# A change to a kernel

A Trainium2 kernel in raw Bass. Each change is traced through the code before it is run; then its result is given, and at the end why.

## The inputs

From the reference program:

~~~python
kernel_name = 'mk_lm_tower_d2_tok_ids512_r4_a0b03f'
~~~

The reference program's inputs, by name, type and shape:

~~~text
x: int32 [4, 512]
itok_BS_0_4999: int32 [4, 512]
fside_BS_numeric_value: float32 [4, 512]
mask_BS_i1_0: int32 [4, 512]
L0_tok_event_table: float32 [5000, 128]
L0_tok_value_table: float32 [1250, 128]
L0_tok_w1: float32 [1, 64]
L0_tok_b1: float32 [64]
L0_tok_w2: float32 [64, 128]
L0_tok_b2: float32 [128]
L0_attn_Wq: float32 [128, 128]
L0_attn_bq: float32 [128]
L0_attn_Wk: float32 [128, 128]
L0_attn_bk: float32 [128]
L0_attn_Wv: float32 [128, 128]
L0_attn_bv: float32 [128]
L0_attn_Wo: float32 [128, 128]
L0_attn_bo: float32 [128]
L0_ffn_Wq: float32 [128, 1024]
L0_ffn_bq: float32 [1024]
L0_ffn_keys: float32 [8, 2, 64, 64]
L0_ffn_w_down: float32 [4096, 128]
L0_ffn_w_up: float32 [4096, 128]
L1_attn_w_q: float32 [128, 512]
L1_attn_w_k: float32 [128, 512]
L1_attn_w_v: float32 [128, 512]
L1_attn_w_out: float32 [512, 128]
L1_attn_b_out: float32 [128]
L1_ffn_gate_weight: float32 [128, 16]
L1_ffn_w1: float32 [16, 128, 128]
L1_ffn_b1: float32 [16, 128]
L1_ffn_w2: float32 [16, 128, 128]
L1_ffn_b2: float32 [16, 128]
~~~

## The kernel

This version passes the check below. Parts that the changes do not touch are left out, as marked.

~~~python
import concourse.bass as bass
from concourse import mybir
from contextlib import ExitStack
def tower(nc, x_idx, val_idx, num_rows, mask_idx, event_table, value_table, tok_w1, tok_b1, tok_w2b2,
          a0_wqkv, a0_bqkv, a0_wo, a0_bo, pk_wqT, pk_bq, pk_keys, pk_down, pk_up,
          a1_wq, a1_wk, a1_wv, a1_wo, a1_bo, moe_gate, moe_w1, moe_b1, moe_w2, moe_b2, out):
    F32, F16, F32R = mybir.dt.float32, mybir.dt.float16, mybir.dt.float32r
    I32, U32, U16 = mybir.dt.int32, mybir.dt.uint32, mybir.dt.uint16
    ALU, ACT, AX = mybir.AluOpType, mybir.ActivationFunctionType, mybir.AxisListType
    ds = bass.ds
    P = 128
    B, S, D = 4, 512, 128
    TPB = S // P
    NT = B * TPB
    EPS = 1e-5
    HD = tok_w1.shape[0]
    H = 8
    UNITS = H * TPB
    DH0 = D // H
    AUG = 32
    HPG = P // AUG
    DH1 = 64
    NK, TOP = 64, 8
    HK = H * TOP
    NU, NV = 128, 32
    HALF = P // 2
    GT = 16
    GP = HALF // GT
    T2 = HALF // 2
    P_UNIT = 1024.0
    NG = NV // 4
    IG = 4
    NE, CAP = 16, S // 16 * 2
    EP = 32
    EMB = (0, 4, 5, 6)
    VD, VP = GP - 1, GP + 1
    LOGITS = (0, 1, 6)
    KEY_BANKS = (1, 2, 3, 0)
    FIRST_QKV = (4, 5, 6, 7)
    DRAIN_QKV = (4, 6, 0, 1)
    ET = (2, 3, 7)
    EARLY_GATHERS = 13
    KT_EARLY = 4
    GATED = 10
    with ExitStack() as ctx:
        def sb(name, shape, dt=F32):
            return ctx.enter_context(nc.sbuf_tensor(name, shape, dt))
        def sem(name):
            return ctx.enter_context(nc.semaphore(name))
        bank = [ctx.enter_context(nc.psum_tensor(f"bank{i}", [P, 512], F32))[:, :] for i in range(2)]
        quad = ctx.enter_context(nc.psum_tensor("quad", [P, 4, 512], F32))
        bank += [quad[:, i, :] for i in range(4)]
        bank += [ctx.enter_context(nc.psum_tensor(f"bank{i}", [P, 512], F32))[:, :] for i in (6, 7)]
# ... lines 54 to 59 left out
        def h_tile(t):
            return h[:, ds(t * D, D)]
# ... lines 62 to 66 left out
        xnT = sb("xnT", [P, S])
# ... lines 68 to 84 left out
        class Scope:
            def __init__(self):
                self.stack = ExitStack()
            def sb(self, name, shape, dt=F32):
                return self.stack.enter_context(nc.sbuf_tensor(name, shape, dt))
            def close(self):
                self.stack.close()
        class AttentionMemory:
            def __init__(self, n, sc, k_parts):
                self.qT = sc.sb(n + "_qT", [P, H, S], F32R)
                self.kT = sc.sb(n + "_kT", [P, k_parts, H, S], F32R)
                self.v = sc.sb(n + "_v", [P, TPB, H, P], F32R)
                self.eT = sc.sb(n + "_eT", [P, 2, 2, TPB, S], F32R)
                self.e = sc.sb(n + "_e", [P, 3, S])
                self.en = sc.sb(n + "_en", [P, 3, S])
                self.negmax = sc.sb(n + "_negmax", [P, 4])
                self.rowsum = sc.sb(n + "_rowsum", [P, 4])
                self.rrec = sc.sb(n + "_rrec", [P, 4])
# ... lines 103 to 159 left out
        def half(q):
            return slice(q * UNITS // 2, (q + 1) * UNITS // 2)
        def weigh_args(t, c, k, weights):
            tok = slice(c * GT + k * GT // 2, c * GT + (k + 1) * GT // 2)
            return (vals.rearrange("p v (q t) -> p v q t", q=2)[:, :, :, tok],
                    relu_in_t[:, t % 2].rearrange("p v (q t) -> p v q t", q=2)[:, :, :, tok],
                    weights.rearrange("p (t q v) -> p v q t", q=2, v=NV), ALU.mult)
        def xnT_tile(t):
            return xnT[:, (t % TPB) * P:(t % TPB + 1) * P]
        sD = Scope()
        mD = AttentionMemory("a1", sD, 2)
        oT1 = sD.sb("oT1", [P, H, S])
        wo1 = sD.sb("wo1", [P, H, D])
        wq1 = wd_t[:, 0:512]
        QP = H // 2
        NP1 = QP + H + TPB
        wk1 = wd_t[:, 1024:2048]
        wv1 = wd_t[:, 2048:2560]
        sD.close()
        sE = Scope()
        w1_flat = wu_t[:, 0:NE * P]
        w2_flat = wu_t[:, NE * P:NE * (P + D)]
        w1e = w1_flat.rearrange("p (e f) -> p e f", e=NE)
        w2e = w2_flat.rearrange("p (e f) -> p e f", e=NE)
        xnT_all = sE.sb("xnT_all", [P, B * S])
# ... lines 185 to 204 left out
            def __init__(self, n):
                self.var = sem(n + "_var_ready")
                self.rstd = sem(n + "_rstd_ready")
                self.xn = sem(n + "_xn_ready")
                self.ps = sem(n + "_xnT_in_psum")
                self.sb = sem(n + "_xnT_in_sbuf")
        lnB, lnC, lnD, lnE = LN("lnB"), LN("lnC"), LN("lnD"), LN("lnE")
# ... lines 212 to 227 left out
        a0, a1 = ATT("a0", mB, oT0, HPG, 1.0), ATT("a1", mD, oT1, 1, DH1 ** -0.5)
# ... lines 229 to 233 left out
        p1_ps, p1_hi, p1_lo = sem("proj1_in_psum"), sem("proj1_hi"), sem("proj1_lo")
# ... lines 235 to 289 left out
        def _(pool):
# ... lines 291 to 297 left out
            def gather(first, stop):
                for n in range(first, stop):
                    t, (rows, idx, table) = n // 2, ((ev_rows, idx_e, event_table), (vv_rows, idx_v, value_table))[n % 2]
                    nc.gpsimd.indirect_dma_start(
                        out=rows[:, t * D:(t + 1) * D], out_offset=None, in_=table,
                        in_offset=bass.IndirectOffsetOnAxis(ap=idx[:, t:t + 1].bitcast(U32), axis=0)).then_inc(gath[t // TPB], 16)
            pool.wait_ge(ld_idx, 32)
            gather(0, EARLY_GATHERS)
            def rstd_step(ln, i, n):
                pool.wait_ge(ln.var, i + 1)
                nc.gpsimd.tensor_tensor(rstd[:, 0:n], veps[:, 0:n], mhalf[:, 0:n], ALU.pow).then_inc(ln.rstd, 1)
# ... lines 309 to 334 left out
            def weigh_second(t):
                for n, (c, k, slot) in enumerate(((0, 0, 2), (0, 1, 0), (1, 1, 1), (2, 1, 0), (3, 1, 1))):
                    pool.wait_ge(g_cp, t * VP + n + 1)
                    if n == 0:
                        pool.wait_ge(relu_rdy, (t + 1) * NG)
                        pool.wait_ge(onehot, (t + 1) * GP)
                    nc.gpsimd.tensor_tensor(*weigh_args(t, c, k, g_sb[:, slot, :])).then_inc(vals_pool, 1)
            def split_p(t):
# ... lines 343 to 351 left out
                nc.gpsimd.tensor_tensor(uvp[:, 3], p32[:].unsqueeze(1).to_broadcast(both), uvp[:, 2],
                                        ALU.subtract).then_inc(p_split, 1)
            def normalise_xn(i):
                if i:
                    pool.wait_ge(lnC.ps, i * TPB)
                pool.drain()
                for j in range(TPB):
                    last = nc.gpsimd.tensor_scalar(xn[:, j, :], h_tile(i * TPB + j), mv[:, j, 0:1], rstd[:, j:j + 1],
                                                   ALU.subtract, ALU.mult)
                last.then_inc(lnC.xn, 1)
# ... lines 362 to 377 left out
        @block.scalar
        def _(act):
            def copy_xnT(ln, i, n=S, src=None, dst=None):
                act.wait_ge(ln.ps, i + 1)
                nc.scalar.copy(xnT[:, 0:n] if dst is None else dst,
                               bank[7][:, 0:n]).then_inc(ln.sb, 1)
            def attention(a, b, next_ln=None, n=None, dst=None, tail=None, early_ln=None):
                m = a.mem
                def exp(s):
                    act.wait_ge(a.mx, b * UNITS + s + 1)
                    if s >= 3:
                        act.wait_ge(a.nr, b * UNITS + s - 2)
                    nc.scalar.activation(m.e[:, s % 3, :], bank[LOGITS[s % 3]][:, :], ACT.Exp,
                                         bias=m.negmax[:, s % 4:s % 4 + 1],
                                         accum_out=m.rowsum[:, s % 4:s % 4 + 1]).then_inc(a.ex, 1)
                def expT_hi(s):
                    hd, j = s // TPB, s % TPB
                    act.wait_ge(a.tr, b * UNITS + s + 1)
                    if j == 0 and hd >= 2:
                        act.wait_ge(a.pv, b * UNITS + TPB * (hd - 1))
                    nc.scalar.copy(m.eT[:, hd % 2, 0, :, j * P:(j + 1) * P],
                                   bank[ET[s % 3]].rearrange("p (c n) -> p c n", c=TPB)).then_inc(a.hi, 1)
                def outT(g):
                    act.wait_ge(a.pv, b * UNITS + TPB * a.group * (g + 1))
                    nc.scalar.copy(a.oT[:, g, :], bank[4 + g % 2]).then_inc(a.ots, 1)
                for s in range(UNITS + 9):
                    if s == UNITS - 3 and early_ln is not None:
                        copy_xnT(early_ln, b + 1)
                    if s < UNITS:
                        exp(s)
                    if 0 <= s - 3 < UNITS:
                        expT_hi(s - 3)
                    done = s - 8
                    if done > 0 and done % (TPB * a.group) == 0:
                        outT(done // (TPB * a.group) - 1)
                    if s == UNITS + 4 and next_ln is not None:
                        copy_xnT(next_ln, b + 1 if n is None else n, dst=dst)
                    if tail is not None:
                        tail(s)
# ... lines 417 to 420 left out
            def copy_kT(b, n):
                act.wait_ge(augT_ps, b * 2 * H + n + 1)
                nc.scalar.copy(mB.kT[:, 0, n, :], bank[n % 4][:, :]).then_inc(augT_act, 1)
            def heads0(b):
                act.wait_ge(qkv_sb, b * TPB + TPB)
# ... lines 426 to 432 left out
                act.wait_ge(k_aug_rdy, b + 1)
                nc.scalar.copy(k_st[:, half(0), :, 0, :].bitcast(F32R), k_aug[:, half(0)].unsqueeze(2).to_broadcast(both)).then_inc(st_hi, 1)
                act.wait_ge(sig2, b + 1)
                nc.scalar.activation(st0[:, 2], st0[:, 1], ACT.Sqrt).then_inc(sigma, 1)
                nc.scalar.copy(k_st[:, half(1), :, 0, :].bitcast(F32R), k_aug[:, half(1)].unsqueeze(2).to_broadcast(both)).then_inc(st_hi, 1)
                nc.scalar.activation(table_out[:, 1:2], ones[0:1, 0:1], ACT.Exp)
                act.wait_ge(nf, b + 1)
# ... lines 440 to 443 left out
                for q in range(2):
                    nc.scalar.copy(q_st[:, half(q), 0:2, :].bitcast(F32R), q_aug[:, half(q)].unsqueeze(2).to_broadcast(both)).then_inc(st_hi, 1)
                for n in range(KT_EARLY, H):
                    copy_kT(b, n)
# ... lines 448 to 452 left out
                for n in range(0, H, 2):
                    act.wait_ge(augT_ps, b * 2 * H + H + n + 1)
                    nc.scalar.copy(mB.qT[:, n, :], bank[n % 4][:, :]).then_inc(augT_act, 1)
            act.wait_ge(consts, 1)
            copy_xnT(lnB, 0)
            for n in range(2):
                act.wait_ge(kw_ps, n + 1)
                nc.scalar.copy(keyw[:, n * 512:(n + 1) * 512], bank[KEY_BANKS[n]][:, :]).then_inc(kw_sb, 1)
            act.wait_ge(kb_zero, 1)
            for n in range(2):
                act.wait_ge(kw_ps, n + 3)
                nc.scalar.copy(keyb[0:1, n * 512:(n + 1) * 512], bank[KEY_BANKS[2 + n]][0:1, :]).then_inc(kw_sb, 1)
            heads0(0)
            with act.Fori(0, B - 1) as b:
                attention(a0, b, early_ln=lnB)
                heads0(b + 1)
            def copy_xnT_tile(t):
                copy_xnT(lnC, t, P, dst=xnT_tile(t))
            def copy_scores(t):
                if t >= 2:
                    act.wait_ge(idx_rdy, t - 1)
                for q in range(2):
                    act.wait_ge(sc_ps, t * 2 + q + 1)
                    nc.scalar.copy(sc[:, t % 2, 4 * q:4 * q + 4].rearrange("p h a n -> p (h a n)"),
                                   bank[q][:, :]).then_inc(sc_sb, 1)
            def relu_inner(t, first, last):
                if first == 0 and t >= 2:
                    act.wait_ge(vals_rdy, (t - 1) * VD)
                    act.wait_ge(vals_pool, (t - 1) * VP)
                for g in range(first, last):
                    act.wait_ge(in_ps, t * NG + g + 1)
                    nc.scalar.activation(relu_in_t[:, t % 2, IG * g:IG * g + IG, :],
                                         bank[g % 2][:, :].rearrange("p (v t) -> p v t", v=IG),
                                         ACT.Relu, scale=1.0 / P_UNIT).then_inc(relu_rdy, 1)
            def expand_indices(t):
                act.wait_ge(idx_rdy, t + 1)
                if t:
                    act.wait_ge(ij_rdy, t)
                for s in range(2):
                    each = i8[:, :, s, :].rearrange("p h a -> p a h").unsqueeze(3).to_broadcast([P, TOP, H, TOP])
                    if s:
                        last = nc.scalar.activation(i8e[:, s], each, ACT.Identity, bias=middle[:, 0:1])
                    else:
                        nc.scalar.mul(i8e[:, s], each, 2.0)
                last.then_inc(i8e_rdy, 1)
            def softmax_exp(t):
                act.wait_ge(best, t + 1)
                nc.scalar.activation(pe_[:], pe_[:], ACT.Exp).then_inc(pexp, 1)
# ... lines 501 to 511 left out
            def copy_weights(t, first, last):
                for c in range(first, last):
                    act.wait_ge(g_ps, t * GP + c + 1)
                    if c == 0:
                        nc.scalar.copy(g_sb[:, 2, :], quad[:, 0, :]).then_inc(g_cp, 1)
                    if c >= 2:
                        act.wait_ge(vals_pool, t * VP + c)
                    nc.scalar.copy(g_sb[:, c % 2, :], quad[:, 2 * (c % 2) + 1, :]).then_inc(g_cp, 1)
            def first_scores(s):
                if s == UNITS + 4:
                    copy_xnT_tile(0)
                if s == UNITS + 6:
                    copy_scores(0)
# ... lines 525 to 548 left out
                if t + 1 < NT:
                    relu_inner(t + 1, 3, 4)
                if t + 2 < NT:
                    expand_indices(t + 2)
                if t + 1 < NT:
                    relu_inner(t + 1, 4, NG)
            def heads1(b):
                for n in range(NP1):
                    act.wait_ge(p1_ps, b * NP1 + n + 1)
                    src = bank[n % 4][:, :]
                    if n < QP:
                        nc.scalar.mul(mD.qT[0:DH1, 2 * n, :], src[0:DH1, :], a1.scale)
                        nc.scalar.mul(mD.qT[DH1:P, 2 * n + 1, :], src[DH1:P, :], a1.scale).then_inc(p1_hi, 1)
                    elif n < QP + H:
                        nc.scalar.copy(mD.kT[:, 0, n - QP, :], src).then_inc(p1_hi, 1)
                    else:
                        nc.scalar.copy(mD.v[:, n - QP - H, :, 0:DH1],
                                       src.rearrange("p (h d) -> p h d", h=H)).then_inc(p1_hi, 1)
            copy_xnT(lnD, 0)
            heads1(0)
            with act.Fori(0, B - 1) as b:
                attention(a1, b, lnD)
                heads1(b + 1)
            attention(a1, B - 1, lnE, 0, xnT_all[:, 0:S])
            for b in range(1, B):
                copy_xnT(lnE, b, dst=xnT_all[:, b * S:(b + 1) * S])
            act.wait_ge(lg_exp_in, 1)
            nc.scalar.activation(logit, logit, ACT.Exp).then_inc(lg_exp, 1)
            def gelu(b, e):
                act.wait_ge(hid_ps, b * NE + e + 1)
                if isinstance(b, int) and b == 0 and e < 2:
                    pass
                else:
                    act.wait_ge(y_ps, b * NE + e - 1)
                nc.scalar.activation(hidT[:, e % 2, :], bank[e % 2][:, :], ACT.Gelu_apprx_tanh,
                                     bias=b1e[:, e:e + 1]).then_inc(hid_sb, 1)
            def keep_y0(e):
                act.wait_ge(y_ps, e + 1)
                nc.scalar.copy(y0[:, e, :], bank[2 + e % 2]).then_inc(y0_sb, 1)
            gelu(0, 0)
            act.wait_ge(affT_ps, 1)
            nc.scalar.copy(affT, bank[7][:, :]).then_inc(affT_sb, 1)
            for e in range(1, NE):
                gelu(0, e)
                keep_y0(e - 1)
                if e == GATED + 1:
                    act.wait_ge(gN_ps, 1)
                    nc.scalar.copy(gN, bank[6][:, :]).then_inc(gN_rdy, 1)
            keep_y0(NE - 1)
            with act.Fori(1, B) as b:
# ... lines 599 to 601 left out
        def _(dve):
            V = nc.vector
            def ln_stats(ln, first, n):
                for j in range(n):
                    V.bn_stats(stats[:, j, :], h_tile(first + j))
                dve.drain()
                for j in range(n):
                    V.bn_aggr(mv[:, j, :], stats[:, j, :])
                dve.drain()
                V.tensor_scalar(veps[:, 0:n], mv[:, 0:n, 1], EPS, None, ALU.add).then_inc(ln.var, 1)
            def ln_scale(ln, i, first, n):
                if ln is lnE and i:
                    dve.wait_ge(ln.ps, i)
                dve.wait_ge(ln.rstd, i + 1)
                for j in range(n):
                    last = V.tensor_scalar(xn[:, j, :], h_tile(first + j), mv[:, j, 0:1], rstd[:, j:j + 1],
                                           ALU.subtract, ALU.mult)
                last.then_inc(ln.xn, 1)
            def layer_norm(ln, i, first, n):
                ln_stats(ln, first, n)
                ln_scale(ln, i, first, n)
            def attention(a, b, next_ln=None, n=None, early_ln=None, drained=None):
                m = a.mem
                n = b + 1 if n is None else n
                def rowmax(s):
                    dve.wait_ge(a.qk, b * UNITS + s + 1)
                    V.tensor_reduce(m.negmax[:, s % 4:s % 4 + 1], bank[LOGITS[s % 3]][:, :], AX.X, ALU.max,
                                    negate=True).then_inc(a.mx, 1)
                def invert(s):
                    dve.wait_ge(a.ex, b * UNITS + s + 1)
                    if s >= 4:
                        dve.wait_ge(a.nr, b * UNITS + s - 3)
                    V.reciprocal(m.rrec[:, s % 4:s % 4 + 1], m.rowsum[:, s % 4:s % 4 + 1]).then_inc(a.rc, 1)
                def expT_lo(s):
                    hd, j = s // TPB, s % TPB
                    dve.wait_ge(a.hi, b * UNITS + s + 1)
                    part = m.eT[:, hd % 2, :, :, j * P:(j + 1) * P]
                    V.tensor_tensor(part[:, 1], bank[ET[s % 3]].rearrange("p (c n) -> p c n", c=TPB),
                                    part[:, 0].bitcast(F32), ALU.subtract).then_inc(a.lo, 1)
                for s in range(UNITS + 4):
                    if s < UNITS:
                        rowmax(s)
                    if 0 <= s - 1 < UNITS:
                        invert(s - 1)
                    if drained is not None:
                        drained(s)
                    if 0 <= s - 4 < UNITS:
                        expT_lo(s - 4)
                    if s == UNITS - 8 and early_ln is not None:
                        ln_stats(early_ln, n * TPB, TPB)
                    if s == UNITS - 5 and early_ln is not None:
                        ln_scale(early_ln, n, n * TPB, TPB)
                    if s == UNITS and next_ln is not None:
                        ln_stats(next_ln, n * TPB, TPB)
                    if s == UNITS + 2 and next_ln is not None:
                        ln_scale(next_ln, n, n * TPB, TPB)
            def residual(a, b):
                dve.wait_ge(a.proj, b + 1)
                V.tensor_tensor(h[:, ds(b * S, S)], h[:, ds(b * S, S)], bank[6], ALU.add).then_inc(a.add, 1)
            V.memset(tanhT[HD:HD + 1, :], 1.0).then_inc(tanh_done, 1)
            V.memset(keyb[:].bitcast(F32), 0.0).then_inc(kb_zero, 1)
            V.memset(q_aug[:], 0.0)
            V.memset(k_aug[:], 0.0)
            V.memset(mB.v[:].bitcast(F32), 0.0).then_inc(v_zero, 1)
            dve.drain()
# ... lines 667 to 670 left out
            def embed_numbers(b):
                dve.wait_ge(emb_ps, b + 1)
                V.tensor_tensor(h[:, b * S:(b + 1) * S].rearrange("p (j d) -> p j d", j=TPB),
                                bank[EMB[b]][:, :].rearrange("p (j d) -> p j d", j=TPB),
                                mask_f[:, b * TPB:(b + 1) * TPB].unsqueeze(2).to_broadcast([P, TPB, D]),
                                ALU.mult).then_inc(emb_masked, 1)
            def embed(b):
                span = slice(b * S, (b + 1) * S)
                dve.wait_ge(gath[b], 16 * 2 * TPB)
                V.tensor_tensor(ev_rows[:, span], ev_rows[:, span], vv_rows[:, span], ALU.add)
                dve.drain()
                V.tensor_tensor(h[:, span], h[:, span], ev_rows[:, span], ALU.add).then_inc(h_ready, 1)
                dve.drain()
            def add_bias(b, j, banks):
                dve.wait_ge(qkv_ps, b * TPB + j + 1)
                V.tensor_tensor(qkv0[:, j, :], bank[banks[j]][:, 0:3 * D], bqkv0[:], ALU.add).then_inc(qkv_sb, 1)
            def heads0(b, before=None):
                def wide(s):
                    return st0[:, s].unsqueeze(3).to_broadcast([P, TPB, H, DH0])
# ... lines 690 to 697 left out
                dve.wait_ge(squares, 3 * b + 1)
                V.tensor_reduce(ka[:, :, :, DH0], k2, AX.X, ALU.add).then_inc(k_aug_rdy, 1)
                dve.drain()
                V.tensor_tensor(dev, q4, wide(0), ALU.subtract).then_inc(dev_rdy, 1)
                dve.drain()
                V.tensor_reduce(st0[:, 3], dev, AX.X, ALU.add, apply_absolute_value=True)
                dve.wait_ge(squares, 3 * b + 2)
                V.tensor_reduce(st0[:, 1], dev2, AX.X, ALU.add)
                dve.drain()
                V.tensor_scalar(st0[:, 1], st0[:, 1], 1.0 / DH0, EPS, ALU.mult, ALU.add).then_inc(sig2, 1)
                dve.wait_ge(squares, 3 * b + 3)
                V.tensor_reduce(st0[:, 8], q2, AX.X, ALU.add)
                def k_low(q):
                    dve.wait_ge(st_hi, 4 * b + q + 1)
                    V.tensor_tensor(k_st[:, half(q), :, 1, :].bitcast(F32R), k_aug[:, half(q)].unsqueeze(2).to_broadcast(both),
                                    k_st[:, half(q), :, 0, :], ALU.subtract).then_inc(st_lo, 1)
                k_low(0)
                dve.wait_ge(sigma, b + 1)
# ... lines 716 to 749 left out
            def keyb_low():
                for n in range(2):
                    dve.wait_ge(kw_sb, n + 3)
                    cols = slice(n * 512, (n + 1) * 512)
                    V.tensor_tensor(keyb[32:33, cols], bank[KEY_BANKS[2 + n]][0:1, :], keyb[0:1, cols].bitcast(F32),
                                    ALU.subtract).then_inc(kb_lo, 1)
# ... lines 756 to 765 left out
            def biases(b):
                def at(s):
                    if s in (UNITS, UNITS + 1):
                        for j in range(2 * (s - UNITS), 2 * (s - UNITS) + 2):
                            add_bias(b, j, DRAIN_QKV)
                return at
# ... lines 772 to 775 left out
            def half_max(t):
                dve.wait_ge(sc_sb, 2 * t + 2)
                for n in range(2 * H):
                    last = V.max(m8[:, n // 2, n % 2, :], sc[:, t % 2, n // 2, n % 2, :])
                last.then_inc(m8_rdy, 1)
            def half_index(t, first, stop):
                if first == 0:
                    dve.wait_ge(m8_rdy, t + 1)
                    if t:
                        dve.wait_ge(i8e_rdy, t)
                for n in range(first, stop):
                    last = V.max_index(i8[:, n // 2, n % 2, :], m8[:, n // 2, n % 2, :], sc[:, t % 2, n // 2, n % 2, :])
                if stop == 2 * H:
                    last.then_inc(idx_rdy, 1)
            def pair_scores():
                V.tensor_tensor(pair_s[:], m8[:, :, 0, :].unsqueeze(3).to_broadcast([P, H, TOP, TOP]),
                                m8[:, :, 1, :].unsqueeze(2).to_broadcast([P, H, TOP, TOP]), ALU.add).then_inc(pair_rdy, 1)
            def pair_max(t):
                dve.wait_ge(pair_rdy, t + 1)
                for n in range(H):
                    last = V.max(b8[:, n, :], pair_s[:, n].rearrange("p a b -> p (a b)"))
                last.then_inc(b8_rdy, 1)
            def pair_index(t):
                dve.wait_ge(b8_rdy, t + 1)
                if t:
                    dve.wait_ge(p_done, t)
                V.tensor_tensor(pe_[:], b8[:], b8[:, :, 0:1].to_broadcast([P, H, TOP]),
                                ALU.subtract).then_inc(best, 1)
                for n in range(H):
                    last = V.max_index(bi[:, n, :], b8[:, n, :], pair_s[:, n].rearrange("p a b -> p (a b)"))
                last.then_inc(bi_rdy, 1)
            def positions(t):
                flat = bi[:].rearrange("p h k -> p (h k)")
                dve.wait_ge(bi_rdy, t + 1)
                V.tensor_scalar(bab[:, 1], flat, TOP - 1, None, ALU.bitwise_and)
                V.tensor_scalar(bab[:, 0], flat, 3, None, ALU.logical_shift_right).then_inc(bab_rdy, 1)
                dve.wait_ge(pexp, t + 1)
                V.tensor_reduce(pz[:, 0], pe_[:], AX.X, ALU.add).then_inc(z_sum, 1)
# ... lines 814 to 848 left out
            def token_pairs(row, n, values):
                return row.rearrange("p (t a) -> p t a", a=2).unsqueeze(2).to_broadcast([P, n, values, 2])
            def one_v_half(t, q):
                n = T2 // 2
                span = slice(q * n, (q + 1) * n)
                dve.wait_ge(uvpT_sb, t + 1)
                V.tensor_tensor(one_v[:, span], iota_v[:].unsqueeze(1).to_broadcast([P, n, NV, 2]),
                                token_pairs(uv[:, t % 2, 1, q * HALF // 2:(q + 1) * HALF // 2], n, NV),
                                ALU.is_equal).then_inc(one_v_rdy, 1)
# ... lines 858 to 868 left out
            def weigh(t, c):
                dve.wait_ge(g_ps, t * GP + c + 1)
                if c == 1:
                    dve.wait_ge(relu_rdy, (t + 1) * NG)
                V.tensor_tensor(*weigh_args(t, c, 0, quad[:, 2 * (c % 2), :])).then_inc(vals_rdy, 1)
            def ffn_residual(t):
                dve.wait_ge(ffn_ps, t + 1)
                V.tensor_tensor(h_tile(t), h_tile(t), bank[6][:, 0:D], ALU.add).then_inc(ffn_add, 1)
            dve.wait_ge(consts, 2)
            for t in range(2):
# ... lines 879 to 913 left out
                    weigh(t, 3)
                    if t + 1 < NT:
                        one_v_half(t + 1, 0)
                        one_v_half(t + 1, 1)
            ffn_residual(NT - 1)
            dve.drain()
            def heads1(b, before=None):
                for n in range(NP1):
                    if n == QP + H and before is not None:
                        residual(a1, before)
                    dve.wait_ge(p1_hi, b * NP1 + n + 1)
                    src = bank[n % 4][:, :]
                    if n < QP:
                        V.scalar_tensor_tensor(mD.qT[DH1:P, 2 * n, :], src[0:DH1, :], a1.scale,
                                               mD.qT[0:DH1, 2 * n, :].bitcast(F32), ALU.mult, ALU.subtract)
                        V.scalar_tensor_tensor(mD.qT[0:DH1, 2 * n + 1, :], src[DH1:P, :], a1.scale,
                                               mD.qT[DH1:P, 2 * n + 1, :].bitcast(F32),
                                               ALU.mult, ALU.subtract).then_inc(p1_lo, 1)
                    elif n < QP + H:
                        V.tensor_tensor(mD.kT[:, 1, n - QP, :], src, mD.kT[:, 0, n - QP, :].bitcast(F32),
                                        ALU.subtract).then_inc(p1_lo, 1)
                    else:
                        part = mD.v[:, n - QP - H, :, :]
                        V.tensor_tensor(part[:, :, DH1:P], src.rearrange("p (h d) -> p h d", h=H),
                                        part[:, :, 0:DH1].bitcast(F32), ALU.subtract).then_inc(p1_lo, 1)
            layer_norm(lnD, 0, 0, TPB)
            heads1(0)
            with dve.Fori(0, B - 1) as b:
                attention(a1, b, lnD)
                heads1(b + 1, b)
            attention(a1, B - 1, lnE, 0)
            layer_norm(lnE, 1, TPB, TPB)
            layer_norm(lnE, 2, 2 * TPB, TPB)
            residual(a1, B - 1)
            dve.drain()
            layer_norm(lnE, B - 1, (B - 1) * TPB, TPB)
            V.memset(aff, 0.0)
# ... lines 951 to 956 left out
            V.tensor_tensor(l3, l3, rmax[:, 0].unsqueeze(2).to_broadcast([P, NT, NE]),
                            ALU.subtract).then_inc(lg_exp_in, 1)
            dve.wait_ge(lg_exp, 1)
            V.tensor_reduce(rmax[:, 0], l3, AX.X, ALU.add)
# ... lines 961 to 976 left out
            for b in range(B):
                dve.wait_ge(b2_ps, b + 1)
                V.tensor_tensor(h[:, b * S:(b + 1) * S], h[:, b * S:(b + 1) * S], bank[4 + b % 2],
                                ALU.add).then_inc(y_add, 1)
            dve.drain()
            def add_y0(e):
                for j in range(TPB):
                    last = V.scalar_tensor_tensor(h[:, j * D:(j + 1) * D], y0[:, e, j * D:(j + 1) * D],
                                                  gN[:, j * P + e:j * P + e + 1], h[:, j * D:(j + 1) * D],
                                                  ALU.mult, ALU.add)
                return last
# ... lines 988 to 1010 left out
        def _(pe):
            mm, tp = nc.tensor.matmul, nc.tensor.transpose
            def transpose_xn(ln, i, n=TPB):
                pe.wait_ge(ln.xn, i + 1)
                for j in range(n):
                    last = tp(bank[7][:, j * P:(j + 1) * P], xn[:, j, :], ident[:])
                last.then_inc(ln.ps, 1)
            def attention(a, b, logits, next_ln=None, n=None, tail=None, early_ln=None, drained=None):
                m = a.mem
                def expT(s):
                    pe.wait_ge(a.nr, b * UNITS + s + 1)
                    if s >= 3:
                        pe.wait_ge(a.lo, b * UNITS + s - 2)
                    if early_ln is not None and s == UNITS - 6:
                        pe.wait_ge(early_ln.sb, b + 2)
                    for c in range(TPB):
                        last = tp(bank[ET[s % 3]][:, c * P:(c + 1) * P], m.en[:, s % 3, c * P:(c + 1) * P], ident[:])
                    last.then_inc(a.tr, 1)
                def pv(s):
                    hd, c = s // TPB, s % TPB
                    g = hd // a.group
                    if c == 0:
                        pe.wait_ge(a.lo, b * UNITS + TPB * (hd + 1))
                    if s % (TPB * a.group) == 0 and g >= 2:
                        pe.wait_ge(a.ots, b * a.groups + g - 1)
                    for part in range(2):
                        last = mm(bank[4 + g % 2], m.v[:, c, hd, :], m.eT[:, hd % 2, part, c, :],
                                  start=(hd % a.group == 0 and c == 0 and part == 0),
                                  stop=(hd % a.group == a.group - 1 and c == TPB - 1 and part == 1))
                    last.then_inc(a.pv, 1)
                for s in range(UNITS + 8):
                    if s < UNITS:
                        if s >= 3:
                            pe.wait_ge(a.ex, b * UNITS + s - 2)
                        logits(s)
                    if drained is not None:
                        drained(s)
                    if 0 <= s - 3 < UNITS:
                        expT(s - 3)
                    if s >= 8:
                        pv(s - 8)
                    if s == UNITS - 4 and early_ln is not None:
                        pe.wait_ge(a.lo, b * UNITS + UNITS - 8)
                        transpose_xn(early_ln, b + 1)
                    if s == UNITS + 3 and next_ln is not None:
                        pe.wait_ge(a.lo, b * UNITS + UNITS - 2)
                        transpose_xn(next_ln, b + 1 if n is None else n)
                    if tail is not None:
                        tail(s)
            def project(a, b, wo, bo, beside=None):
                pe.wait_ge(a.ots, b * a.groups + a.groups)
                for j in range(TPB):
                    dst = bank[6][:, j * D:(j + 1) * D]
                    for g in range(a.groups):
                        mm(dst, a.oT[:, g, j * P:(j + 1) * P], wo(g), start=(g == 0), stop=False)
                    last = mm(dst, ones[0:1, :], bo, start=False, stop=True)
                    if j == TPB - 1:
                        last.then_inc(a.proj, 1)
                    elif beside is not None:
                        beside(j)
# ... lines 1071 to 1090 left out
            def logits0(s):
                hd, j = s // TPB, s % TPB
                mm(bank[LOGITS[s % 3]][:, :], mB.qT[:, hd, j * P:(j + 1) * P], mB.kT[:, 0, hd, :],
                   start=True, stop=True).then_inc(a0.qk, 1)
            def project0(b):
                project(a0, b, lambda g: wo0[:, g, :], bo0[:])
            def qkv_product(j, banks):
                mm(bank[banks[j]][:, 0:3 * D], xnT[:, j * P:(j + 1) * P], wqkv0[:], start=True, stop=True).then_inc(qkv_ps, 1)
            def qkv_products(b):
                def at(s):
                    if s == UNITS - 1:
                        pe.wait_ge(lnB.sb, b + 2)
                        qkv_product(0, DRAIN_QKV)
                    if s == UNITS:
                        pe.wait_ge(a0.ex, b * UNITS + UNITS - 2)
                        qkv_product(1, DRAIN_QKV)
                    if s == UNITS + 1:
                        for j in (2, 3):
                            pe.wait_ge(a0.ex, b * UNITS + UNITS + j - 3)
                            qkv_product(j, DRAIN_QKV)
                return at
            def heads0(b, before=None):
                if before is None:
                    pe.wait_ge(lnB.sb, b + 1)
# ... lines 1115 to 1121 left out
                for n in range(2 * H):
# ... lines 1123 to 1127 left out
                    if n >= 4:
                        if n - 4 < H or n % 2 == 0:
                            pe.wait_ge(augT_act, b * 12 + (n - 3 if n - 4 < H else H + (n - 4 - H) // 2 + 1))
                        else:
                            pe.wait_ge(augT_dve, b * 4 + (n - 4 - H) // 2 + 1)
# ... lines 1133 to 1146 left out
            def transpose_tile(t):
                pe.wait_ge(lnC.xn, t // TPB + 1)
                if t >= 2:
                    pe.wait_ge(uvpT_sb, max(min(t - 1, 2), t - 2))
                tp(bank[7][:, 0:P], xn[:, t % TPB, :], ident[:]).then_inc(lnC.ps, 1)
            def score_products(t, inner_done):
                pe.wait_ge(lnC.sb, t + 1)
                if inner_done:
                    pe.wait_ge(relu_rdy, inner_done * NG)
                elif t:
                    pe.wait_ge(sc_sb, 2 * t)
                for q in range(2):
                    span = slice(q * 512, (q + 1) * 512)
                    mm(bank[q][:, :], xnT_tile(t), keyw[:, span], start=True, stop=False)
                    mm(bank[q][:, :], ones_r[:], keyb[:, span], start=False, stop=True).then_inc(sc_ps, 1)
            def scores(t, inner_done):
                transpose_tile(t)
                score_products(t, inner_done)
            def first_scores(s):
                if s == UNITS + 3:
                    pe.wait_ge(a0.lo, B * UNITS - 2)
                    transpose_tile(0)
                if s == UNITS + 5:
                    pe.wait_ge(a0.ex, B * UNITS)
                    score_products(0, 0)
# ... lines 1172 to 1175 left out
            def transpose_uvp(t):
                pe.wait_ge(uv_rdy, t + 1)
                pe.wait_ge(p_split, t + 1)
                if t:
                    pe.wait_ge(uvpT_sb, t)
                for n in range(4):
                    last = tp(uvpT16[:, n], uvp[:, n].rearrange("p q k -> p (q k)"), ident16[:])
                last.then_inc(uvpT_ps, 1)
            def inner(t, newest):
                for g in range(NG):
                    if newest is not None and g < 2:
                        pe.wait_ge(sc_sb, newest * 2 + g + 1)
                    else:
                        pe.wait_ge(relu_rdy, t * NG + g - 1)
                    for q in range(IG):
                        last = mm(bank[g % 2][:, q * P:(q + 1) * P], wd[:, IG * g + q, :], xnT_tile(t),
                                  start=True, stop=True)
                    last.then_inc(in_ps, 1)
# ... lines 1194 to 1212 left out
            def combine(t):
                pe.wait_ge(vals_rdy, (t + 1) * VD)
                pe.wait_ge(vals_pool, (t + 1) * VP)
                if t:
                    pe.wait_ge(ffn_add, t)
                for v in range(NV):
                    last = mm(bank[6][:, 0:D], vals[:, v, :], wu[:, v, :], start=(v == 0), stop=(v == NV - 1))
                last.then_inc(ffn_ps, 1)
# ... lines 1221 to 1235 left out
            pe.wait_ge(ld_a1, 64)
            def logits1(s):
                hd, j = s // TPB, s % TPB
                for part in range(2):
                    last = mm(bank[LOGITS[s % 3]][:, :], mD.qT[:, hd, j * P:(j + 1) * P], mD.kT[:, part, hd, :],
                              start=(part == 0), stop=(part == 1))
                last.then_inc(a1.qk, 1)
            def project1(b, beside=None):
                pe.wait_ge(ld_wo1, 16)
                project(a1, b, lambda g: wo1[:, g, :], bo1[:], beside)
            def heads1(b, before=None):
                pe.wait_ge(lnD.sb, b + 1)
                for n in range(NP1):
                    if n == QP + H and before is not None:
                        project1(before)
                    if n >= 4:
                        pe.wait_ge(p1_lo, b * NP1 + n - 3)
                    if n < QP + H:
                        w = wq1[:, n * P:(n + 1) * P] if n < QP else wk1[:, (n - QP) * P:(n - QP + 1) * P]
                        last = mm(bank[n % 4][:, :], w, xnT[:], start=True, stop=True)
                    else:
                        j = n - QP - H
                        last = mm(bank[n % 4][:, :], xnT[:, j * P:(j + 1) * P], wv1, start=True, stop=True)
                    last.then_inc(p1_ps, 1)
                pe.wait_ge(p1_lo, (b + 1) * NP1)
            transpose_xn(lnD, 0)
            heads1(0)
            with pe.Fori(0, B - 1) as b:
                attention(a1, b, logits1, lnD)
                heads1(b + 1, b)
            def transpose_early(j):
                if j in (0, 2):
                    b = 1 + j // 2
                    pe.wait_ge(lnE.sb, b)
                    transpose_xn(lnE, b)
            attention(a1, B - 1, logits1, lnE, 0)
            project1(B - 1, transpose_early)
            def gate(b):
                pe.wait_ge(lnE.sb, b + 1)
                for j in range(TPB):
                    last = mm(bank[6][:, (j * B + b) * NE:(j * B + b + 1) * NE],
                              xnT_all[:, b * S + j * P:b * S + (j + 1) * P], gate_w[:], start=True, stop=True)
                last.then_inc(lg_ps, 1)
            pe.wait_ge(ld_moe, 80)
            pe.wait_ge(a1.add, B)
            gate(0)
            gate(1)
            pe.wait_ge(lnE.sb, B - 1)
            transpose_xn(lnE, B - 1)
            gate(2)
            gate(3)
            def up(b, e):
                if not (isinstance(b, int) and b == 0 and e < 2):
                    pe.wait_ge(hid_sb, b * NE + e - 1)
                mm(bank[e % 2][:, :], w1e[:, e, :], xnT_all[:, ds(b * S, S)], start=True, stop=True).then_inc(hid_ps, 1)
            def down(b, e):
                pe.wait_ge(hid_sb, b * NE + e + 1)
                for j in range(TPB):
                    last = mm(bank[2 + e % 2][:, j * D:(j + 1) * D], hidT[:, e % 2, j * P:(j + 1) * P], w2e[:, e, :],
                              start=True, stop=True)
                last.then_inc(y_ps, 1)
            def b2_term(b):
                if b >= 2:
                    pe.wait_ge(y_add, b - 1)
                for j in range(TPB):
                    last = mm(bank[4 + b % 2][:, j * D:(j + 1) * D], gT[b * EP:(b + 1) * EP, j * P:(j + 1) * P],
                              b2e[b * EP:(b + 1) * EP, :], start=True, stop=True)
                last.then_inc(b2_ps, 1)
# ... lines 1304 to 1329 left out
_OUT = ((4, 512, 128), "float32")
def kernel(**inputs):
# ... lines 1332 to 1335 left out
    P, H, NK = 128, 8, 64
    c = np.ascontiguousarray
    def twice(w):
        return c(np.broadcast_to(w.reshape(P, 8, 1, 64), (P, 8, 2, 64))).reshape(P, 1024)
    def by_distance(w):
        w = w.reshape(64, 2, 32, P)
        return c(np.stack([w[:, 0, ::-1], w[:, 1]], 1)).reshape(P, 32, P)
# ... lines 1343 to 1381 left out
    aps = {k: nc.dram_tensor("in_" + k, a.shape, mybir.dt.from_np(a.dtype), kind="ExternalInput").ap()
           for k, a in arrays.items()}
    out = nc.dram_tensor("out_0", _OUT[0], mybir.dt.float32, kind="ExternalOutput").ap()
# ... lines 1385 to 1388 left out
~~~

## The check

Each version is built for the chip and then run in the instruction-level simulator with its race detector on. The run must end, and the outputs must be finite and agree with the reference within bounds. A version can fail by a data race, a semaphore race, a deadlock, NaN or inf, wrong values, a read of memory that it has not written, or a refusal by the build. The simulator fills memory that was never written with NaN and refuses most reads of bytes that still belong to an earlier tile. The race detector takes semaphore waits and drains, with what follows from them, as order. Queue order serves between TensorE's matmuls and transposes, except in the row-tile case below; on another engine it does not order a compute instruction's write after an earlier compute instruction's read, whatever the distance. It also counts as data races, when nothing orders them, two engines on one PSUM bank and 32-partition quadrant, reads included; two matmuls from different row tiles of one tiling mode into one bank and quadrant; and two Pool instructions in which different Q7 cores both read or both write the same 16 partitions, the cores being counted from each operand's start partition. A wait on an engine's compute instruction covers its earlier compute instructions. Most reads of SBUF or PSUM bytes last written under another tensor's name are refused, padding included.

## Change 1, to the kernel above

~~~diff
--- before.py
+++ after.py
@@ -172,7 +172,9 @@
         wo1 = sD.sb("wo1", [P, H, D])
         wq1 = wd_t[:, 0:512]
         QP = H // 2
-        NP1 = QP + H + TPB
+        NQK = QP + H
+        NP1 = NQK + TPB
+        V_BANK = (7, 2, 3, 4)
         wk1 = wd_t[:, 1024:2048]
         wv1 = wd_t[:, 2048:2560]
         sD.close()
@@ -381,7 +383,7 @@
                 act.wait_ge(ln.ps, i + 1)
                 nc.scalar.copy(xnT[:, 0:n] if dst is None else dst,
                                bank[7][:, 0:n]).then_inc(ln.sb, 1)
-            def attention(a, b, next_ln=None, n=None, dst=None, tail=None, early_ln=None):
+            def attention(a, b, next_ln=None, n=None, dst=None, tail=None, early_ln=None, filled=None):
                 m = a.mem
                 def exp(s):
                     act.wait_ge(a.mx, b * UNITS + s + 1)
@@ -405,6 +407,8 @@
                         copy_xnT(early_ln, b + 1)
                     if s < UNITS:
                         exp(s)
+                    if filled is not None:
+                        filled(s)
                     if 0 <= s - 3 < UNITS:
                         expT_hi(s - 3)
                     done = s - 8
@@ -552,24 +556,35 @@
                     expand_indices(t + 2)
                 if t + 1 < NT:
                     relu_inner(t + 1, 4, NG)
+            def values1(b, j):
+                act.wait_ge(p1_ps, b * NP1 + NQK + j + 1)
+                nc.scalar.copy(mD.v[:, j, :, 0:DH1],
+                               bank[V_BANK[j]].rearrange("p (h d) -> p h d", h=H)).then_inc(p1_hi, 1)
             def heads1(b):
-                for n in range(NP1):
+                for n in range(NQK):
                     act.wait_ge(p1_ps, b * NP1 + n + 1)
                     src = bank[n % 4][:, :]
                     if n < QP:
                         nc.scalar.mul(mD.qT[0:DH1, 2 * n, :], src[0:DH1, :], a1.scale)
                         nc.scalar.mul(mD.qT[DH1:P, 2 * n + 1, :], src[DH1:P, :], a1.scale).then_inc(p1_hi, 1)
-                    elif n < QP + H:
+                    else:
                         nc.scalar.copy(mD.kT[:, 0, n - QP, :], src).then_inc(p1_hi, 1)
-                    else:
-                        nc.scalar.copy(mD.v[:, n - QP - H, :, 0:DH1],
-                                       src.rearrange("p (h d) -> p h d", h=H)).then_inc(p1_hi, 1)
+                values1(b, 0)
+                values1(b, 1)
+            def values_late(b):
+                def at(s):
+                    if s == 1:
+                        values1(b, 2)
+                        values1(b, 3)
+                return at
             copy_xnT(lnD, 0)
             heads1(0)
-            with act.Fori(0, B - 1) as b:
-                attention(a1, b, lnD)
+            attention(a1, 0, lnD, filled=values_late(0))
+            heads1(1)
+            with act.Fori(1, B - 1) as b:
+                attention(a1, b, lnD, filled=values_late(b))
                 heads1(b + 1)
-            attention(a1, B - 1, lnE, 0, xnT_all[:, 0:S])
+            attention(a1, B - 1, lnE, 0, xnT_all[:, 0:S], filled=values_late(B - 1))
             for b in range(1, B):
                 copy_xnT(lnE, b, dst=xnT_all[:, b * S:(b + 1) * S])
             act.wait_ge(lg_exp_in, 1)
@@ -620,7 +635,7 @@
             def layer_norm(ln, i, first, n):
                 ln_stats(ln, first, n)
                 ln_scale(ln, i, first, n)
-            def attention(a, b, next_ln=None, n=None, early_ln=None, drained=None):
+            def attention(a, b, next_ln=None, n=None, early_ln=None, drained=None, filled=None):
                 m = a.mem
                 n = b + 1 if n is None else n
                 def rowmax(s):
@@ -645,6 +660,8 @@
                         invert(s - 1)
                     if drained is not None:
                         drained(s)
+                    if filled is not None:
+                        filled(s)
                     if 0 <= s - 4 < UNITS:
                         expT_lo(s - 4)
                     if s == UNITS - 8 and early_ln is not None:
@@ -657,7 +674,7 @@
                         ln_scale(next_ln, n, n * TPB, TPB)
             def residual(a, b):
                 dve.wait_ge(a.proj, b + 1)
-                V.tensor_tensor(h[:, ds(b * S, S)], h[:, ds(b * S, S)], bank[6], ALU.add).then_inc(a.add, 1)
+                V.tensor_tensor(h[:, ds(b * S, S)], h[:, ds(b * S, S)], bank[6 if a is a0 else 5], ALU.add).then_inc(a.add, 1)
             V.memset(tanhT[HD:HD + 1, :], 1.0).then_inc(tanh_done, 1)
             V.memset(keyb[:].bitcast(F32), 0.0).then_inc(kb_zero, 1)
             V.memset(q_aug[:], 0.0)
@@ -917,10 +934,20 @@
                         one_v_half(t + 1, 1)
             ffn_residual(NT - 1)
             dve.drain()
-            def heads1(b, before=None):
-                for n in range(NP1):
-                    if n == QP + H and before is not None:
+            def values1(b, j):
+                dve.wait_ge(p1_hi, b * NP1 + NQK + j + 1)
+                part = mD.v[:, j, :, :]
+                V.tensor_tensor(part[:, :, DH1:P], bank[V_BANK[j]].rearrange("p (h d) -> p h d", h=H),
+                                part[:, :, 0:DH1].bitcast(F32), ALU.subtract).then_inc(p1_lo, 1)
+            def values_late(b, before=None):
+                def at(s):
+                    if s < 3:
+                        values1(b, s + 1)
+                    if s == 3 and before is not None:
                         residual(a1, before)
+                return at
+            def heads1(b):
+                for n in range(NQK):
                     dve.wait_ge(p1_hi, b * NP1 + n + 1)
                     src = bank[n % 4][:, :]
                     if n < QP:
@@ -929,19 +956,18 @@
                         V.scalar_tensor_tensor(mD.qT[0:DH1, 2 * n + 1, :], src[DH1:P, :], a1.scale,
                                                mD.qT[DH1:P, 2 * n + 1, :].bitcast(F32),
                                                ALU.mult, ALU.subtract).then_inc(p1_lo, 1)
-                    elif n < QP + H:
+                    else:
                         V.tensor_tensor(mD.kT[:, 1, n - QP, :], src, mD.kT[:, 0, n - QP, :].bitcast(F32),
                                         ALU.subtract).then_inc(p1_lo, 1)
-                    else:
-                        part = mD.v[:, n - QP - H, :, :]
-                        V.tensor_tensor(part[:, :, DH1:P], src.rearrange("p (h d) -> p h d", h=H),
-                                        part[:, :, 0:DH1].bitcast(F32), ALU.subtract).then_inc(p1_lo, 1)
+                values1(b, 0)
             layer_norm(lnD, 0, 0, TPB)
             heads1(0)
-            with dve.Fori(0, B - 1) as b:
-                attention(a1, b, lnD)
-                heads1(b + 1, b)
-            attention(a1, B - 1, lnE, 0)
+            attention(a1, 0, lnD, filled=values_late(0))
+            heads1(1)
+            with dve.Fori(1, B - 1) as b:
+                attention(a1, b, lnD, filled=values_late(b, b - 1))
+                heads1(b + 1)
+            attention(a1, B - 1, lnE, 0, filled=values_late(B - 1, B - 2))
             layer_norm(lnE, 1, TPB, TPB)
             layer_norm(lnE, 2, 2 * TPB, TPB)
             residual(a1, B - 1)
@@ -1015,7 +1041,7 @@
                 for j in range(n):
                     last = tp(bank[7][:, j * P:(j + 1) * P], xn[:, j, :], ident[:])
                 last.then_inc(ln.ps, 1)
-            def attention(a, b, logits, next_ln=None, n=None, tail=None, early_ln=None, drained=None):
+            def attention(a, b, logits, next_ln=None, n=None, tail=None, early_ln=None, drained=None, begun=0):
                 m = a.mem
                 def expT(s):
                     pe.wait_ge(a.nr, b * UNITS + s + 1)
@@ -1039,7 +1065,7 @@
                                   stop=(hd % a.group == a.group - 1 and c == TPB - 1 and part == 1))
                     last.then_inc(a.pv, 1)
                 for s in range(UNITS + 8):
-                    if s < UNITS:
+                    if begun <= s < UNITS:
                         if s >= 3:
                             pe.wait_ge(a.ex, b * UNITS + s - 2)
                         logits(s)
@@ -1060,7 +1086,7 @@
             def project(a, b, wo, bo, beside=None):
                 pe.wait_ge(a.ots, b * a.groups + a.groups)
                 for j in range(TPB):
-                    dst = bank[6][:, j * D:(j + 1) * D]
+                    dst = bank[6 if a is a0 else 5][:, j * D:(j + 1) * D]
                     for g in range(a.groups):
                         mm(dst, a.oT[:, g, j * P:(j + 1) * P], wo(g), start=(g == 0), stop=False)
                     last = mm(dst, ones[0:1, :], bo, start=False, stop=True)
@@ -1243,32 +1269,47 @@
             def project1(b, beside=None):
                 pe.wait_ge(ld_wo1, 16)
                 project(a1, b, lambda g: wo1[:, g, :], bo1[:], beside)
-            def heads1(b, before=None):
+            def heads1(b):
                 pe.wait_ge(lnD.sb, b + 1)
-                for n in range(NP1):
-                    if n == QP + H and before is not None:
-                        project1(before)
+                for n in range(NQK):
                     if n >= 4:
                         pe.wait_ge(p1_lo, b * NP1 + n - 3)
-                    if n < QP + H:
-                        w = wq1[:, n * P:(n + 1) * P] if n < QP else wk1[:, (n - QP) * P:(n - QP + 1) * P]
-                        last = mm(bank[n % 4][:, :], w, xnT[:], start=True, stop=True)
-                    else:
-                        j = n - QP - H
-                        last = mm(bank[n % 4][:, :], xnT[:, j * P:(j + 1) * P], wv1, start=True, stop=True)
-                    last.then_inc(p1_ps, 1)
+                    w = wq1[:, n * P:(n + 1) * P] if n < QP else wk1[:, (n - QP) * P:(n - QP + 1) * P]
+                    mm(bank[n % 4][:, :], w, xnT[:], start=True, stop=True).then_inc(p1_ps, 1)
+            def values1(b, j):
+                mm(bank[V_BANK[j]][:, :], xnT[:, j * P:(j + 1) * P], wv1, start=True, stop=True).then_inc(p1_ps, 1)
+            def begin1(b, before=None):
+                values1(b, 0)
+                pe.wait_ge(p1_lo, b * NP1 + NQK - 1)
+                values1(b, 1)
+                pe.wait_ge(p1_lo, b * NP1 + NQK)
+                for s in range(3):
+                    logits1(s)
+                values1(b, 2)
+                if before is not None:
+                    pe.wait_ge(a1.ots, before * H + H - 1)
+                values1(b, 3)
+                if before is not None:
+                    project1(before)
                 pe.wait_ge(p1_lo, (b + 1) * NP1)
             transpose_xn(lnD, 0)
             heads1(0)
-            with pe.Fori(0, B - 1) as b:
-                attention(a1, b, logits1, lnD)
-                heads1(b + 1, b)
+            begin1(0)
+            attention(a1, 0, logits1, lnD, begun=3)
+            heads1(1)
+            with pe.Fori(1, B - 1) as b:
+                begin1(b, b - 1)
+                pe.wait_ge(a1.add, b)
+                attention(a1, b, logits1, lnD, begun=3)
+                heads1(b + 1)
+            begin1(B - 1, B - 2)
+            pe.wait_ge(a1.add, B - 1)
             def transpose_early(j):
                 if j in (0, 2):
                     b = 1 + j // 2
                     pe.wait_ge(lnE.sb, b)
                     transpose_xn(lnE, b)
-            attention(a1, B - 1, logits1, lnE, 0)
+            attention(a1, B - 1, logits1, lnE, 0, begun=3)
             project1(B - 1, transpose_early)
             def gate(b):
                 pe.wait_ge(lnE.sb, b + 1)
~~~

### Trace

1. The diff, hunk by hunk.
   - Constants: NQK = 12, NP1 = 16 as before, V_BANK = (7, 2, 3, 4).
   - ACT: `attention` gains `filled`, called after `exp(s)`. `values1` copies a V bank to `mD.v` and increments p1_hi. `heads1` does n = 0..11 plus V 0 and 1; V 2 and 3 come at s = 1. Batch 0 is peeled from the loop.
   - DVE: `attention` gains `filled`, called after `rowmax(s)`, `invert(s - 1)` and `drained`. V 0 is in `heads1`, V 1..3 are at s = 0..2, and `residual(a1, before)` is at s = 3. The a1 residual reads bank 5 instead of 6.
   - PE: `attention` gains `begun`, which skips the first logits. a1's `project` writes bank 5. `heads1` does n = 0..11. `begin1` issues V 0..3, logits 0..2 and `project1(before)`, then waits p1_lo 16(b+1). After it stands a new `pe.wait_ge(a1.add, b)`.

2. Counts for p1_ps, p1_hi and p1_lo. Each batch gives 12 + 4 = 16 on each, matching NP1. V tile j waits for `b * NP1 + NQK + j + 1`, so batch 0 uses 13, 14, 15, 16 and batch 1 uses 29 to 32. PE issues V in order 0, 1, 2, 3, ACT handles them in that order, and DVE follows. The counts close.

3. Is bank 7 free for V 0? Its last contents are the lnD transposes, read by ACT's `copy_xnT`; PE's `heads1` begins with `pe.wait_ge(lnD.sb, b + 1)`. The older ET use of bank 7 (last s = 29, since 29 % 3 = 2) is covered by the wait `a.lo, b * UNITS + UNITS - 2` before those transposes. This closes.

4. Are banks 2 and 3 free for V 1 and V 2? Bank 2 last held n = 10, and PE waits p1_lo at `b * NP1 + NQK - 1` = 11, meaning n = 0..10 are finished on DVE, which itself followed ACT through p1_hi. Bank 3 held n = 11, and the wait for 12 covers it. Both close.

5. Are banks 0, 1 and 6 free for the early logits? Banks 0 and 1 held n = 8 and n = 9, covered by p1_lo 12, which also makes all of qT and kT ready. In the previous batch bank 6 held logits s = 29, and logits 31 waited a.ex for 30 units, so exp(29) and the rowmax before it are done. For batch 0, the last `ffn_residual` read of bank 6 precedes the DVE layer norm whose lnD.xn PE awaits. This closes.

6. Bank 4 for V 3 and bank 5 for the projection. In batch 1, `before` = 0 and PE waits a1.ots >= 7, so `outT(6)`, the last reader of bank 4, is done. `project` waits ots >= 8, so `outT(7)` has freed bank 5. For batch 0, `combine` waited on vals_rdy and vals_pool, which follow the quad reads. The later PV write of group 0 to bank 4 comes after p1_lo 16. This closes.

7. Does batch 0 get through the new interleaving? PE: V 0, V 1, logits 0..2 (a1.qk = 3), V 2, V 3, then a wait for p1_lo 16.
   - DVE s = 0: rowmax(0), V 1.
   - ACT s = 0: exp(0). ACT s = 1: exp(1) after rowmax(1), then V 2 and V 3.
   - DVE s = 1: rowmax(1), invert(0), V 2. DVE s = 2: rowmax(2), invert(1), V 3, so p1_lo = 16.

   PE then enters `attention(a1, 0, logits1, lnD, begun=3)` and issues logits 3. DVE has `values_late(0)` with `before` None, so no residual falls at s = 3. Batch 0 runs, and a1.qk ends at 32. `heads1(1)` follows on each engine.

8. Does batch 1 get through? In the first trip of the Fori loops b = 1 and `before` = 0. PE runs `begin1(1, 0)`: V 0, V 1, logits 0..2 (a1.qk = 35), V 2, V 3, `project1(0)` into bank 5 with a1.proj = 1, then the wait for p1_lo 32. DVE and ACT reach that count as in step 7, because the V 3 subtraction at DVE s = 2 needs only logits 0..2, ex through s = 1 and p1_hi 32. PE passes this wait.

9. Next on PE is `pe.wait_ge(a1.add, b)`, that is a1.add >= 1. Who raises it? Only `residual(a1, ...)` on DVE, through `.then_inc(a.add, 1)`. Batch 0's attention contained none, so the first one is `residual(a1, 0)`, placed by `if s == 3 and before is not None:` in batch 1's DVE attention.

   What precedes that call at s = 3? The DVE loop body first runs `rowmax(s)`, whose first line is `dve.wait_ge(a.qk, b * UNITS + s + 1)`. With b = 1 and s = 3 the value is 36. `filled(s)` comes only later in the same body, after `invert(s - 1)`.

   Who brings a1.qk to 36? `begin1` loops `for s in range(3)` and left it at 35. Unit 3 is issued by PE's attention under `begun <= s < UNITS`, which stands after `pe.wait_ge(a1.add, b)`.

   So PE waits for a1.add = 1, which DVE raises after rowmax(3); rowmax(3) waits for a1.qk = 36, which PE raises after a1.add = 1. The cycle is closed.

10. Can another engine break it? ACT at s = 3 runs exp(3), which waits a1.mx from rowmax(3), so it stalls too. Pool raises neither a1.qk nor a1.add in any printed line; the increments appear only through `logits1` and `residual`. DVE is one in-order queue (the Trainium skill describes its queue as strict FIFO), so the residual cannot overtake the waiting rowmax. Stale credit is also absent: a1.add is separate from a0.add, and its count equals the batch number in the later `pe.wait_ge(a1.add, B - 1)`.

11. Remaining places, briefly. `mD.v` is rewritten by ACT's batch 1 `heads1` only after `outT(7)`, which waited for every PV product of batch 0. xnT's V reads in `begin1` precede the next lnD transposes on PE, so the next copy into it follows them. `oT1` is read by `project1(0)` before any new PV product that could lead to an `outT`. No earlier race shows on the way through batch 0 and the start of batch 1.

12. Weighing: the banks and counts of batch 0 close, and batch 1 reaches a circular wait on every schedule: PE on a1.add >= 1, DVE on a1.qk >= 36, ACT behind DVE. The lines left out hold no part of this cycle. The forecast is a deadlock in the second batch of the a1 attention.

Verdict before the run: it deadlocks (chance of passing: 2 in 100).

### Result

The version deadlocked.

~~~text
DeadlockException: Deadlock detected!
simulate(): machine quiescent with 8 timeline(s) still parked — deadlock:
  Core 0: DVE waits for PE, PE waits for DVE.
  The program has branches, so an instruction said to be still to come may never run.
  Core 0: DVE is stuck at I-6291 (TensorReduce, kernel.py:643): a1_logits_in_psum (Sem150) is 35 and must be >= 36. PE I-12991 (Matmult, kernel.py:1266) adds 1 on each pass of its loop, and PE is stuck in that loop at I-14523; 63 more instructions would add to it.
  Core 0: PE is stuck at I-14523 (FusedRegOps, just before kernel.py:1266): a1_h_added (Sem161) is 0 and must be >= 1. DVE I-6295 (TensorTensor, kernel.py:677) would add 1, but comes 3 instructions after I-6291, where DVE is stuck; 2 more instructions would add to it.
  Core 0: PL is stuck at I-818 (TensorTensor, kernel.py:319): a1_sum_inverted (Sem153) is 34 and must be >= 35. DVE I-6273 (Reciprocal, kernel.py:649) adds 1 on each pass of its loop, and DVE is stuck in that loop at I-6291; 63 more instructions would add to it.
  Core 0: SP is stuck at I-82 (DMACopy, kernel.py:288): sequence_done (Sem232) is 0 and must be >= 1. DVE I-7849 (ISA, kernel.py:1032) would add 1, but comes 652 instructions after I-6291, where DVE is stuck; 1 more instruction would add to it.
  Core 0: ACT is stuck at I-2676 (EventSemaphore, just before kernel.py:392): a1_max_ready (Sem151) is 35 and must be >= 36. DVE I-6261 (
~~~

## Trying a fix

Step 9 of the trace found this fault. The message matches it: DVE's rowmax has `a1_logits_in_psum` at 35 and needs 36, while PE has `a1_h_added` at 0 and needs 1. A repair must place the residual before any wait on logits unit 3. At s == 2 it still follows V 3 and keeps PE's guard on bank 5.

~~~diff
--- before.py
+++ after.py
@@ -944,5 +944,5 @@
                     if s < 3:
                         values1(b, s + 1)
-                    if s == 3 and before is not None:
+                    if s == 2 and before is not None:
                         residual(a1, before)
                 return at
~~~

At s = 2 DVE needs only logits 0..2, exp(1) and V 3, all supplied before PE waits on a1.add. `values1` runs first, so p1_lo reaches 32 and PE is released from `begin1`; the projection is already issued. The residual then raises a1.add before rowmax(3). Counts stay the same, and bank 5 stays guarded until the residual has read it. What remains is a second fault in later batches or in left-out load lines, which seems unlikely. Chance of passing: 87 in 100.

The patched version passed the check.

The run confirms that one moved line ends the deadlock and that no second fault shows; the patched version was not run on a chip. It cures the fault. "A repair must place the residual before any wait on logits unit 3" is false: PE's wait could instead move behind logits 3, before pv(4) first writes bank 5 at s = 12. With the patch, as in change 1, PE's wait stays ahead of logits 3, so PE still holds them until the residual is done.

## Why change 1 failed

The deciding rule: each engine's queue runs in order and stops at an unmet wait, so an increment that stands behind a wait cannot help to meet it. The trace's count and the message show it. Before the change, DVE's `heads1` ran the residual ahead of the next batch's attention, and PE had no wait on a1.add between batches. A chip would hang too; the Trainium skill's page on debugging hangs lists an unsatisfiable set of semaphore waits as a cause.

The trace in hindsight. Step 9 decided it, with step 8 supplying the count of logits issued.

Step 5 is false in "logits 31 waited a.ex for 30 units": the wait is `s - 2`, so 29 units, which covers exp(28) and not exp(29). Bank 6 is still free, because `pe.wait_ge(lnD.sb, b + 1)` follows an ACT copy issued after exp(29).

The result settles the doubt in step 10 whether another engine could break the cycle. The trace named no second fault. The patched version's pass agrees with the bank checks in steps 3 to 6 on the simulator only. Step 10's statement about Pool rested on printed lines, with parts left out.

To carry over. When the first units of a pipelined loop are hoisted ahead of a wait, count what the hoisted part supplies, and check that the instruction raising the awaited semaphore sits on its engine before any wait for the next unit.
